# A change to a kernel

A Trainium2 kernel in raw Bass. Each change is traced through the code before it is run; then its result is given, and at the end why.

## The inputs

The reference program's inputs, by name, type and shape:

~~~text
x: float32 [2, 256, 512]
ctx_4096: float32 [2, 512, 512]
mask_1x1xSxS2_ff0: float32 [1, 1, 256, 512]
L0_xattn_x1_scale: float32 [1]
L0_xattn_x1_zp: float32 [1]
L0_xattn_x2_scale: float32 [1]
L0_xattn_x2_zp: float32 [1]
L0_ffn_w1: int32 [5504, 64]
L0_ffn_s1: float32 [11008]
L0_ffn_w2: int32 [5504, 64]
L0_ffn_s2: float32 [11008]
L0_ffn_w3: int32 [5504, 64]
L0_ffn_s3: float32 [11008]
L1_xattn_q_proj_w: float32 [4096, 512]
L1_xattn_k_proj_w: float32 [1024, 512]
L1_xattn_v_proj_w: float32 [1024, 512]
L1_xattn_o_proj_w: float32 [512, 4096]
L1_xattn_q_norm_w: float32 [128]
L1_xattn_k_norm_w: float32 [128]
L1_ffn_gate_w: float32 [8, 512]
L1_ffn_gate_b: float32 [8]
L1_ffn_expert_w: float32 [8, 512, 512]
L1_ffn_expert_b: float32 [8, 512]
~~~

## The kernel

This version passes the check below. Parts that the changes do not touch are left out, as marked.

~~~python
# ... lines 1 to 3 stand in the diff
ALU = mybir.AluOpType
ACT = mybir.ActivationFunctionType
AX = mybir.AxisListType
F32 = mybir.dt.float32
F16 = mybir.dt.float16
BF16 = mybir.dt.bfloat16
I32 = mybir.dt.int32
P = 128
B, S, S2, D = 2, 256, 512, 512
T = B * S // P
C = D // P
KT = S2 // P
HEADS, KV, HD = 32, 8, 128
REP = HEADS // KV
G = KV * B
QT = S // P
# ... lines 20 to 22 left out
EXPERTS = 8
# ... lines 24 to 27 left out
SC_COLS = SC_N8 + STEPS
CROSS_BANKS = [6, 7, 2, 3]
V_BANKS = [[0, 1, 4, 5], [0, 1, 2, 3]]
TURN_BANKS = {1: [6, 7, 4, 5], 2: [4, 5, 6, 7], 3: [4, 5, 6, 7]}
START_PIECES = [[], [], [(2, [0, 1, 2, 3])], [], [(3, [0, 1])], [(3, [2])], [(3, [3])], []]
# ... lines 33 to 38 stand in the diff
MID = 128.0
BIG = 3.0e38
WV, WQ, WO = 4, 6, 14
ITEMS = 30
ITEM = 2048
FFN_INT, FFN_SC = 1024, 1536
def kernel_program(nc, x_in, stream, nat_in, ffn_int, ffn_scale, mask_in, small_in, shift_in, ident_in, bias_in, sort_in, out):
    with ExitStack() as ctx:
        def sem(name):
            return ctx.enter_context(nc.semaphore(name))
        arena = ctx.enter_context(nc.sbuf_tensor("arena", [P, 204 * 256], F32))
        def at(kib, n, dtype):
            words = n if dtype in (F32, I32) else n // 2
            a = arena[:, kib * 256:kib * 256 + words]
            return a if dtype == F32 else a.bitcast(dtype)
        x_res = at(0, T * D, F32).rearrange("p (t d) -> p t d", t=T)
        xn = at(8, T * D, F32).rearrange("p (t d) -> p t d", t=T)
# ... lines 56 to 82 left out
        q1 = at(192, T * D, BF16).rearrange("p (t n) -> p t n", t=T)
# ... lines 84 to 94 left out
        q_all = at(124, 2 * G * REP * S, F16)
# ... lines 96 to 112 left out
        ident_h = at(196, P, F16)
        before = at(197, P, BF16)
        oneT = at(198, T * P, F16)[0:EXPERTS, :].rearrange("e (t n) -> e t n", t=T)
        bias_f = at(200, D, F32)[0:EXPERTS, :]
        bias_hl = [at(202, D, F16)[0:EXPERTS, :], at(203, D, F16)[0:EXPERTS, :]]
        def sb(name, shape, dtype):
            return ctx.enter_context(nc.sbuf_tensor(name, shape, dtype))
        ident = sb("ident", [P, P], F32)
        ident_b = sb("ident_b", [P, P], BF16)
        ones_b = sb("ones_b", [P, P], BF16)
        small = sb("small", [P, 56], F32)
        shift = sb("shift", [P, 6], I32)
        eps = sb("eps", [P, 1], F32)
        eps_q = sb("eps_q", [P, 1], F32)
        cst = sb("cst", [P, 12], F32)
        gate_hi = sb("gate_hi", [P, C * EXPERTS], F16)
        gate_lo = sb("gate_lo", [P, C * EXPERTS], F16)
        ln_st = sb("ln_st", [P, T, 6], F32)
        ln_mv = sb("ln_mv", [P, T, 2], F32)
        ln_sd = sb("ln_sd", [P, T], F32)
        ln_r = sb("ln_r", [P, T], F32)
        row_sum = sb("row_sum", [P, T], F32)
        row_term = sb("row_term", [P, T], F32)
        table = sb("table", [P, 2], F32)
        sumsq = sb("sumsq", [P, 2, REP], F32)
# ... lines 138 to 150 stand in the diff
        starts = at(151, EXPERTS + 1, F32)
        passed = at(152, EXPERTS - 1, F32)
        step_e = at(153, STEPS, F32)
        step_key = at(154, STEPS, F32)
        tile_key = at(155, T, F32)
# ... lines 156 to 158 left out
        bank = [ctx.enter_context(nc.psum_tensor(f"bank{i}", [P, 512], F32)) for i in range(8)]
# ... lines 160 to 217 left out
        h_cut_hi = sem("h_cut_hi")
        h_cut_lo = sem("h_cut_lo")
        ffn_tile = sem("ffn_tile")
        ffn_out = sem("ffn_out")
        scored = sem("scored")
# ... lines 223 to 229 stand in the diff
        pv_done = sem("pv_done")
        o_hi = sem("o_hi")
        o_lo = sem("o_lo")
        o_group = sem("o_group")
        o_out = sem("o_out")
# ... lines 235 to 257 left out
        def wait(eng, s, count):
            if not (isinstance(count, int) and count <= 0):
                eng.wait_ge(s, count)
        def chunks(a):
            return a.rearrange("p (c n) -> p c n", c=C)
        def q_part(g, lo, at_, n):
            return q_all[:, bass.ds(g * (2 * REP * S) + lo * (REP * S) + at_, n)]
# ... lines 265 to 271 left out
        def _(sp):
            def load_item(r, slot):
                sp.wait_ge(cut_lo, 2 * C if isinstance(r, int) and r < 4 else C * (r - 1))
                sp.dma_start(ring[:, slot, :], stream[r]).then_inc(ring_in[slot], 16)
            def load_ffn(j, par):
                wait(sp, w2_scaled, j - 1)
# ... lines 278 to 285 left out
            sp.dma_start(ident[:], ident_in).then_inc(const_in, 16)
# ... lines 287 to 295 left out
            with sp.Fori(1, HT // 2) as m:
# ... lines 297 to 320 left out
            def turn_p(g, par, u):
                if u % 4 == 0:
                    wait(sp, pv_done, 2 * g + u // 4 - 3)
# ... lines 324 to 330 left out
            for u in range(4):
                sp.wait_ge(p_landed[u], 16 * G)
            load_item(WO + 1, 1)
            sp.wait_ge(pv_done, 2 * G - 3)
            load_item(WO + 2, 0)
            sp.wait_ge(masked, 8 * G)
            sp.wait_ge(pv_done, 2 * G)
# ... lines 338 to 348 left out
        def _(pool):
# ... lines 350 to 356 left out
            for t in range(T):
                then(nc.gpsimd.tensor_scalar(xn[:, t, :], x_res[:, t, :], ln_mv[:, t, 0:1], ln_r[:, t:t + 1],
                                             ALU.subtract, ALU.mult))
                nc.gpsimd.tensor_scalar(xn[:, t, :], xn[:, t, :], cst[:, 0:1], small[:, 1:2],
                                        ALU.mult, ALU.add).then_inc(x_scaled, 1)
# ... lines 362 to 402 left out
            for t in range(T):
                pool.wait_ge(xn_hi_cut, t + 1)
                nc.gpsimd.tensor_tensor(xn_lo[:, t, :], xn[:, t, :], xn_hi[:, t, :], ALU.subtract).then_inc(
                    xn_lo_cut, 1)
        @block.scalar
        def _(act):
            def cut(r, par, target, scale, pieces=range(C)):
                for p in pieces:
                    if p == 0:
                        act.wait_ge(ring_in[par], 8 * (r - par))
                    nc.scalar.activation(target[:, p, :], chunks(ring[:, par, :])[:, p, :], ACT.Copy,
                                         scale=scale).then_inc(cut_hi, 1)
            def layer_norm_std(stage, t0, t1):
                act.wait_ge(ln_stats, T * stage + t1)
                nc.scalar.activation(ln_sd[:, t0:t1], ln_mv[:, t0:t1, 1], ACT.Sqrt, bias=eps[:]).then_inc(ln_std, 1)
            def turned_x(stage, tiles=range(T)):
                for t in tiles:
                    act.wait_ge(xT_turned, T * (stage - 1) + t + 1)
                    nc.scalar.activation(xT_hi[:, :, t * P:(t + 1) * P],
                                         bank[TURN_BANKS[stage][t]][:].rearrange("p (c n) -> p c n", c=C),
                                         ACT.Copy).then_inc(xT_cut_hi, 1)
            def norm_square(n, par, square, source, bias=eps, scale=1.0 / HD):
                act.wait_ge(n_proj, n + 1)
                wait(act, n_inv, n - 1)
                for h in range(REP):
                    nc.scalar.activation(square[:, h * HD:(h + 1) * HD], source[:, h * HD:(h + 1) * HD],
                                         ACT.Square, scale=1.0 / W_SCALE,
                                         accum_out=sumsq[:, par, h:h + 1]).then_inc(n_square, 1)
                act.wait_ge(n_square, REP * (n + 1))
                nc.scalar.activation(rms[:, par, :], sumsq[:, par, :], ACT.Sqrt, bias=bias[:],
                                     scale=scale).then_inc(n_rms, 1)
            def norm_hi(n, par, target, weight):
                act.wait_ge(n_turned, n + 1)
                nc.scalar.activation(target, bank[2 + par][:].rearrange("p (h n) -> p h n", h=REP), ACT.Copy,
                                     scale=weight).then_inc(n_hi, 1)
            def first_cut(p):
                act.wait_ge(start_in[p], 32)
                for r in range(2):
                    nc.scalar.activation(cut_target(r)[0][:, p, :], chunks(ring[:, r, :])[:, p, :], ACT.Copy,
                                         scale=[1.0, W_SCALE][r]).then_inc(cut_hi, 1)
# ... lines 443 to 454 left out
            def v_cut_piece(i):
                piece = bass.ds(i * 512, 512)
                nc.scalar.activation(wv_flat[0][:, piece], ring_flat[:, piece], ACT.Copy,
                                     scale=W_SCALE).then_inc(cut_hi, 1)
# ... lines 459 to 478 left out
            nc.scalar.activation(gate_hi[:], small[:, 24:56], ACT.Copy, scale=W_SCALE).then_inc(cst_ready, 1)
            def v_step(half, i, par):
# ... lines 481 to 483 left out
                nc.scalar.activation(v_hi[:, REP * half:REP * half + REP, bass.ds(i * P, P)],
                                     bank[V_BANKS[half][par]][:].rearrange("p (h n) -> p h n", h=REP), ACT.Copy,
                                     scale=1.0 / W_SCALE).then_inc(v_cut_hi, 1)
# ... lines 487 to 491 left out
            def w13_floats(j, par):
                act.wait_ge(w13_nibbles, j + 1)
                wait(act, w13_cut_lo, j - 1)
                nc.scalar.activation(w13_f[par], nib[:, 0:1024], ACT.Copy).then_inc(w13_float, 1)
            def w2_floats(j, par):
                act.wait_ge(w2_nibbles, j + 1)
                wait(act, w2_cut_lo, j - 1)
                nc.scalar.activation(w2_f[par], nib[:, 1024:1536], ACT.Copy).then_inc(w2_float, 1)
            def w13_hi_part(j, par):
                act.wait_ge(w13_scaled, j + 1)
                wait(act, ab_done, j - 1)
                nc.scalar.activation(w13_hi[par], w13_f[par], ACT.Copy, scale=W_SCALE).then_inc(w13_cut_hi, 1)
            def w2_hi_part(j, par):
                act.wait_ge(w2_scaled, j + 1)
                wait(act, ffn_tile, j - 1)
                nc.scalar.activation(w2_hi[par], w2_f[par], ACT.Copy, scale=W_SCALE).then_inc(w2_cut_hi, 1)
            def weights_in(j, par):
                if not (isinstance(j, int) and not 0 <= j + 2 < HT):
                    w2_floats(j + 2, par)
                if not (isinstance(j, int) and j + 3 >= HT):
                    w13_floats(j + 3, 1 - par)
            def weights_cut(j, par):
                if not (isinstance(j, int) and not 0 <= j + 2 < HT):
                    w13_hi_part(j + 2, par)
                if not (isinstance(j, int) and not 0 <= j + 1 < HT):
# ... lines 517 to 527 left out
            def q_cut(kv, par, pieces=range(C)):
                if 0 in pieces and not (isinstance(kv, int) and kv < 2):
                    act.wait_ge(n_proj, 16 + 4 * kv - 4)
                cut(WQ + kv, par, chunks(wq_hi[par]), W_SCALE, pieces)
            def ffn_step(j, par):
                weights_in(j, par)
                act.wait_ge(ab_done, j + 1)
                wait(act, h_ready, j - 1)
                nc.scalar.activation(xn[:, par, :], bank[2 * par][:], ACT.Silu, scale=1.0 / W_SCALE).then_inc(silu_a, 1)
                act.wait_ge(h_ready, j + 1)
                wait(act, ffn_tile, j - 1)
                nc.scalar.activation(h_hi[par], xn[:, 2 + par, :], ACT.Copy).then_inc(h_cut_hi, 1)
# ... lines 540 to 542 left out
            with act.Fori(1, 4) as m:
# ... lines 544 to 551 left out
            def o_cut(kv, par, pieces=range(C)):
                wait(act, o_group, kv - 1)
                first = isinstance(kv, int) and kv < 2
                cut(WO + kv if first else 2 * kv + 13, par if first else 1, chunks(wo_hi[par]), W_SCALE, pieces)
            def q_group(kv, par):
                for t in range(T):
                    if isinstance(kv, int) and kv + 1 >= KV:
                        o_cut(0, 0, Q_PIECES[t])
                    elif not (isinstance(kv, int) and kv == 0):
                        q_cut(kv + 1, 1 - par, Q_PIECES[t])
                    if not (isinstance(kv, int) and kv == 0 and t < 2):
# ... lines 563 to 570 left out
            q_group(1, 1)
            with act.Fori(1, 3) as m:
                q_group(2 * m, 0)
                q_group(2 * m + 1, 1)
            q_group(6, 0)
# ... lines 576 to 586 stand in the diff
                        act.wait_ge(cut_lo, C * WO)
# ... lines 588 to 604 stand in the diff
            with act.Fori(2, G) as g:
                for u in range(8):
                    attend(g, u)
            p_hi_part(G - 1, 7)
# ... lines 609 to 618 stand in the diff
            with act.Fori(1, KV // 2) as m:
                e_cut(2 * m - 2, 4 * m + 12, 0)
                o_cut(2 * m, 0)
                e_cut(2 * m - 1, 4 * m + 14, 0)
                o_cut(2 * m + 1, 1)
            e_cut(EXPERTS - 2, ITEMS - 2, 0)
            e_cut(EXPERTS - 1, ITEMS - 1, 1)
            def xn_hi_part(t):
                act.wait_ge(xn_ready, 2 * T + t + 1)
                nc.scalar.activation(xn_hi[:, t, :], xn[:, t, :], ACT.Copy).then_inc(xn_hi_cut, 1)
# ... lines 629 to 639 left out
            for c in range(C):
                act.wait_ge(sort_hi, c + 1)
                nc.scalar.activation(xs_hi[:, c, :], bank[4 + c][:], ACT.Copy).then_inc(xs_hi_ready, 1)
            for t in range(T):
                act.wait_ge(perm_turned, t + 1)
                nc.scalar.activation(permT[:, t, :], bank[4 + t][:].bitcast(F16)[:, 0:512], ACT.Copy).then_inc(
                    permT_ready, 1)
            for t in range(T):
                act.wait_ge(e_added, EXPERTS + t)
                nc.scalar.activation(ys_hi[:, t, :], ys[:, t * D:(t + 1) * D], ACT.Copy).then_inc(ys_hi_cut, 1)
        @block.vector
        def _(dve):
# ... lines 652 to 656 left out
            def cut(c, par, hi, lo, scale, pieces=range(C)):
                for p in pieces:
                    dve.wait_ge(cut_hi, C * c + p + 1)
                    nc.vector.scalar_tensor_tensor(lo[:, p, :], chunks(ring[:, par, :])[:, p, :], scale,
# ... lines 661 to 664 left out
            def layer_norm_out(stage, t):
                dve.wait_ge(ln_std, 1 + T * (stage - 1) + t + 1)
                then(nc.vector.reciprocal(ln_r[:, t:t + 1], ln_sd[:, t:t + 1]))
                nc.vector.tensor_scalar(xn[:, t, :], x_res[:, t, :], ln_mv[:, t, 0:1], ln_r[:, t:t + 1],
# ... lines 669 to 675 left out
            def norm_scale(n, par, unit, source):
                dve.wait_ge(n_rms, n + 1)
                nc.vector.reciprocal(inv_rms[:, par, :], rms[:, par, :]).then_inc(n_inv, 1)
                dve.wait_ge(n_inv, n + 1)
                if unit is k_unit:
                    wait(dve, n_turned, n - 1)
                else:
                    wait(dve, q_cut_lo, n - 17)
                nc.vector.scalar_tensor_tensor(
                    unit[:, par, :].rearrange("p (h n) -> p h n", h=REP),
                    source[:].rearrange("p (h n) -> p h n", h=REP), 1.0 / W_SCALE,
                    inv_rms[:, par, :].unsqueeze(2).broadcast_to([P, REP, HD]), ALU.mult,
# ... lines 688 to 705 left out
            def k_step(half, i, par):
                norm_scale(8 * half + i, par, k_unit, bank[par])
                if not (isinstance(i, int) and i < 2):
# ... lines 709 to 716 left out
            def quantise_tokens(t):
                dve.wait_ge(x_scaled, t + 1)
                then(nc.vector.tensor_scalar(xn[:, t, :], xn[:, t, :], 255.0, 0.0, ALU.min, ALU.max))
                then(nc.vector.tensor_scalar(q1[:, t, :], xn[:, t, :], ROUND, ROUND + MID, ALU.add,
                                             ALU.subtract))
                nc.vector.tensor_reduce(row_sum[:, t:t + 1], q1[:, t, :], AX.X, ALU.add).then_inc(q1_ready, 1)
            def quantise_context(b):
                dve.wait_ge(nat_scaled, b + 1)
                nc.vector.tensor_scalar(q2[:, b, :, :], chunks(nat[:, b, :]), ROUND, ROUND + MID,
                                        ALU.add, ALU.subtract).then_inc(q2_ready, 1)
            def turned_q1(t):
                dve.wait_ge(q1_turned, t + 1)
                nc.vector.tensor_copy(q1T[:, :, t * P:(t + 1) * P],
                                      bank[6 + t % 2][:].bitcast(BF16)[:, 0:KT * P].rearrange(
                                          "p (k n) -> p k n", k=KT)).then_inc(q1T_ready, 1)
            def constants_and_stats():
                dve.wait_ge(const_in, 48)
                nc.vector.tensor_copy(ident_b[:], ident[:])
                then(nc.vector.reciprocal(cst[:, 0:1], small[:, 0:1]))
                nc.vector.reciprocal(cst[:, 1:2], small[:, 2:3])
                nc.vector.tensor_tensor(cst[:, 2:3], small[:, 0:1], small[:, 2:3], ALU.mult)
                nc.vector.tensor_scalar(cst[:, 3:4], small[:, 1:2], -1.0, MID, ALU.mult, ALU.add)
                then(nc.vector.tensor_scalar(cst[:, 4:5], small[:, 3:4], -1.0, MID, ALU.mult, ALU.add))
                then(nc.vector.tensor_tensor(cst[:, 5:6], cst[:, 3:4], cst[:, 4:5], ALU.mult))
                then(nc.vector.tensor_scalar(cst[:, 5:6], cst[:, 5:6], float(S2), None, ALU.mult))
                then(nc.vector.tensor_scalar(cst[:, 10:11], small[:, 4:5], float(HD) ** -0.25, None, ALU.mult))
# ... lines 743 to 745 left out
            def first_rstd():
                dve.wait_ge(ln_std, 1)
                then(nc.vector.reciprocal(ln_r[:], ln_sd[:]))
                then(nc.vector.tensor_tensor(first[:], ln_r[:], ln_r[:], ALU.mult))
                then(nc.vector.scalar_tensor_tensor(first[:], ln_mv[:, :, 1], eps[:], first[:], ALU.add, ALU.mult))
                then(nc.vector.tensor_scalar(first[:], first[:], -0.5, 1.5, ALU.mult, ALU.add))
                nc.vector.tensor_tensor(ln_r[:], ln_r[:], first[:], ALU.mult).then_inc(ln_rstd, 1)
# ... lines 753 to 771 left out
            with dve.Fori(1, 3) as m:
# ... lines 773 to 793 left out
            then(nc.vector.tensor_scalar(row_term[:], row_sum[:], cst[:, 4:5], cst[:, 5:6], ALU.mult, ALU.add))
# ... lines 795 to 797 left out
            for t in range(T + 1):
                if t < T:
                    dve.wait_ge(cross_done, t + 1)
                    ins = nc.vector.scalar_tensor_tensor(cross[:, t % 2, :], bank[CROSS_BANKS[t]][:],
                                                         row_term[:, t:t + 1], col_term[:, t // QT, :],
                                                         ALU.add, ALU.add)
# ... lines 804 to 811 left out
            def unpack_w13(j, par):
                dve.wait_ge(ffn_in[par], 16 * (j + 2 - par))
                wait(dve, w13_float, j)
# ... lines 815 to 820 left out
            def unpack_w2(j, par):
                wait(dve, w2_float, j)
# ... lines 823 to 858 left out
            def ffn_step(j, par):
                weights_in(j, par)
                dve.wait_ge(silu_a, j + 1)
                wait(dve, h_cut_lo, j - 1)
                nc.vector.scalar_tensor_tensor(xn[:, 2 + par, :], xn[:, par, :], 1.0 / W_SCALE,
                                               bank[2 * par + 1][:], ALU.mult, ALU.mult).then_inc(h_ready, 1)
                dve.wait_ge(h_cut_hi, j + 1)
                nc.vector.tensor_tensor(h_lo[par], xn[:, 2 + par, :], h_hi[par], ALU.subtract).then_inc(h_cut_lo, 1)
# ... lines 867 to 869 left out
            with dve.Fori(1, 4) as m:
# ... lines 871 to 876 left out
            def q_norm(kv, t):
                m = 4 * kv + t
                norm_scale(16 + m, t % 2, xn[:, 0:2, :], bank[Q_BANKS[t]])
                dve.wait_ge(n_unit, 16 + m + 1)
                wait(dve, q_landed[t], 16 * kv)
                nc.vector.tensor_scalar(q_nat[t][:, 0:D], xn[:, t % 2, :], 1.0, None, ALU.mult).then_inc(q_cut_hi, 1)
            def residual(stage, done, banks, scale):
                lag = 1 if stage == 2 else 2
                for t in range(T + lag):
                    if t < T:
                        dve.wait_ge(done, t + 1)
                        then(nc.vector.scalar_tensor_tensor(x_res[:, t, :], banks[t][:], scale, x_res[:, t, :],
                                                            ALU.mult, ALU.add))
# ... lines 890 to 898 left out
            def o_cut(kv, par, pieces=range(C)):
                first = isinstance(kv, int) and kv < 2
                cut(WO + kv if first else 2 * kv + 13, par if first else 1, chunks(wo_hi[par]),
                    chunks(wo_lo[par]), W_SCALE, pieces)
            def q_group(kv, par):
                for t in range(T):
                    if isinstance(kv, int) and kv + 1 >= KV:
                        o_cut(0, 0, Q_PIECES[t])
                    elif not (isinstance(kv, int) and kv == 0):
                        q_cut(kv + 1, 1 - par, Q_PIECES[t])
                    if not (isinstance(kv, int) and kv == 0 and t < 2):
                        q_norm(kv, t)
            q_group(0, 0)
            q_group(1, 1)
            with dve.Fori(1, 3) as m:
                q_group(2 * m, 0)
# ... lines 915 to 962 stand in the diff
            dve.wait_ge(pv_done, 2 * G)
            with dve.Fori(1, KV // 2) as m:
                e_cut(2 * m - 2, 4 * m + 12, 0)
                o_cut(2 * m, 0)
# ... lines 967 to 978 left out
            nc.vector.tensor_copy(ident_h, ident[:])
            residual(3, o_out, bank[0:4], 1.0 / (W_SCALE * O_SCALE))
            def over(a, shape):
                return a.broadcast_to(shape)
# ... lines 983 to 986 left out
            then(nc.vector.scalar_tensor_tensor(lg[:], bank[0][:, 0:T * EXPERTS].rearrange("p (t e) -> p t e", t=T),
                                                1.0 / W_SCALE, over(gate_bias.unsqueeze(1), te), ALU.mult, ALU.add))
            then(nc.vector.tensor_reduce(top[:], lg[:], AX.X, ALU.max))
            then(nc.vector.tensor_tensor(cand[:], lg[:], over(top[:].unsqueeze(2), te), ALU.is_lt))
            then(nc.vector.scalar_tensor_tensor(cand[:], cand[:], float(EXPERTS), over(index.unsqueeze(1), te),
                                                ALU.mult, ALU.add))
            then(nc.vector.tensor_reduce(first[:], cand[:], AX.X, ALU.min))
            chosen_of = over(first[:].unsqueeze(2), te)
            then(nc.vector.tensor_tensor(onehot[:], over(index.unsqueeze(1), te), chosen_of, ALU.is_equal))
            nc.vector.tensor_copy(choice_b, onehot[:])
            nc.vector.tensor_tensor(below, over(iota[:, 0:EXPERTS + 1].unsqueeze(1), [P, T, EXPERTS + 1]),
                                    over(first[:].unsqueeze(2), [P, T, EXPERTS + 1]), ALU.is_gt).then_inc(chosen, 1)
            dve.wait_ge(counted, 1)
            counts = bank[1][:, 0:T * EXPERTS].rearrange("p (t e) -> p t e", t=T)
            then(nc.vector.tensor_tensor(cand[:], onehot[:], counts, ALU.mult))
            nc.vector.tensor_copy(starts, bank[1][:, T * EXPERTS:T * EXPERTS + EXPERTS + 1])
            then(nc.vector.tensor_reduce(place, cand[:], AX.X, ALU.add))
# ... lines 1004 to 1014 left out
            then(nc.vector.tensor_reduce(passed, c73, AX.X, ALU.add))
            then(nc.vector.tensor_tensor(passed, passed, index[:, 0:EXPERTS - 1], ALU.add))
# ... lines 1017 to 1020 left out
            then(nc.vector.tensor_reduce(step_e, ce, AX.X, ALU.add))
            nc.vector.tensor_copy(step_e_int, step_e).then_inc(steps_ready, 1)
            then(nc.vector.scalar_tensor_tensor(step_key, step_e, -7.0, sort_c[:, SC_N8:SC_N8 + STEPS],
                                                ALU.mult, ALU.add))
# ... lines 1025 to 1028 left out
            then(nc.vector.tensor_reduce(tile_key, ct, AX.X, ALU.add))
            then(nc.vector.tensor_tensor(tile_key, tile_key, sort_c[:, SC_TILE8:SC_TILE8 + T], ALU.add))
# ... lines 1031 to 1045 left out
            for n in range(STEPS):
# ... lines 1047 to 1050 left out
                wait(dve, e_added, n)
                nc.vector.scalar_tensor_tensor(rows, bank[n % 4][:], step_mask[:, n:n + 1], rows, ALU.mult,
                                               ALU.add).then_inc(e_added, 1)
# ... lines 1054 to 1056 left out
            for t in range(T):
                dve.wait_ge(moe_out, t + 1)
                nc.vector.tensor_tensor(x_res[:, t, :], bank[4 + t][:], x_res[:, t, :], ALU.add).then_inc(result, 1)
        @block.tensor
        def _(pe):
            def three(out_ap, pairs, start=True, stop=True):
                n = 0
                for (w_hi, w_lo), (m_hi, m_lo) in pairs:
                    for w, m in ((w_hi, m_hi), (w_hi, m_lo), (w_lo, m_hi)):
                        mm = nc.tensor.matmul(out_ap, w, m, start=start and n == 0,
                                              stop=stop and n == 3 * len(pairs) - 1, skip_group_check=True)
                        n += 1
                return mm
            def turn_x(stage, tiles=range(T)):
                for t in tiles:
                    pe.wait_ge(xn_ready, T * (stage - 1) + t + 1)
                    for c in range(C):
                        mm = nc.tensor.transpose(bank[TURN_BANKS[stage][t]][:, c * P:(c + 1) * P], xn[:, t, c * P:(c + 1) * P],
                                                 ident[:])
                    mm.then_inc(xT_turned, 1)
            def norm_turn(n, par, unit):
                pe.wait_ge(n_unit, n + 1)
                wait(pe, n_lo, n - 1)
                for h in range(REP):
                    mm = nc.tensor.transpose(bank[2 + par][:, h * HD:(h + 1) * HD],
                                             unit[:, par, h * HD:(h + 1) * HD], ident[:])
                mm.then_inc(n_turned, 1)
# ... lines 1084 to 1088 left out
            def k_step(half, i, par):
                n = 8 * half + i
                wait(pe, n_unit, n - 1)
                if isinstance(n, int) and n == 0:
                    for c in range(C):
                        pe.wait_ge(cut_lo, 2 * (c + 1))
                        mm = three(bank[0][:], [((cT_hi[:, c, 0:P], cT_lo[:, c, 0:P]),
# ... lines 1096 to 1098 left out
                    mm.then_inc(n_proj, 1)
                else:
                    kv_project(i, par, half, wk_hi, wk_lo).then_inc(n_proj, 1)
                if not (isinstance(n, int) and n < 2):
# ... lines 1103 to 1108 left out
            with pe.Fori(2, 4) as m:
# ... lines 1110 to 1112 left out
            with pe.Fori(0, 4) as m:
# ... lines 1114 to 1116 left out
            def v_step(half, i, par):
                n = 8 * half + i
                wait(pe, v_cut_lo, n - 3)
                kv_project(i, V_BANKS[half][par], half, wv_hi, wv_lo).then_inc(v_proj, 1)
            def turn_q1(t):
                pe.wait_ge(q1_ready, t + 1)
                wait(pe, q1T_ready, t - 1)
                for c in range(KT):
                    mm = nc.tensor.transpose(bank[6 + t % 2][:].bitcast(BF16)[:, c * P:(c + 1) * P],
                                             q1[:, t, c * P:(c + 1) * P], ident_b[:])
                mm.then_inc(q1_turned, 1)
            def sum_columns(b):
                pe.wait_ge(q2_ready, b + 1)
                for c in range(KT):
                    mm = nc.tensor.matmul(bank[4 + b][:], ones_b[:], q2[:, b, c, :], start=(c == 0),
                                          stop=(c == KT - 1))
                mm.then_inc(col_sum, 1)
            turn_q1(0)
# ... lines 1135 to 1145 left out
            for t in range(T):
                for c in range(KT):
                    mm = nc.tensor.matmul(bank[CROSS_BANKS[t]][:], q1T[:, c, t * P:(t + 1) * P], q2[:, t // QT, c, :],
                                          start=(c == 0), stop=(c == KT - 1))
                mm.then_inc(cross_done, 1)
# ... lines 1151 to 1160 left out
            with pe.Fori(0, 2) as m:
                for u in range(4):
                    v_step(1, 4 * m + u, u)
            def ffn_ab(j, par):
                pe.wait_ge(w13_cut_lo, j + 1)
                wait(pe, h_ready, j - 1)
                for mat in range(2):
                    mm = three(bank[2 * par + mat][:],
# ... lines 1169 to 1171 left out
                mm.then_inc(ab_done, 1)
            def ffn_down(j, par, start=False, stop=False):
                pe.wait_ge(h_cut_lo, j + 1)
                pe.wait_ge(w2_cut_lo, j + 1)
                for t in range(T):
                    tok = slice(t * P, (t + 1) * P)
                    mm = three(bank[4 + t][:], [((h_hi[par][:, tok], h_lo[par][:, tok]), (w2_hi[par], w2_lo[par]))],
                               start=start, stop=stop)
                    if stop:
                        mm.then_inc(ffn_out, 1)
                if not stop:
                    mm.then_inc(ffn_tile, 1)
# ... lines 1184 to 1189 left out
            with pe.Fori(1, HT // 2) as m:
# ... lines 1191 to 1197 left out
            def token_unit(where, t, w_hi, w_lo, stage=None):
                tok = slice(t * P, (t + 1) * P)
                for c in range(C):
                    if c == C // 2 and stage and t + 1 < T:
                        turn_x(stage, [t + 1])
                    mm = three(where[:], [((xT_hi[:, c, tok], xT_lo[:, c, tok]),
                                           (w_hi[:, c * 512:(c + 1) * 512], w_lo[:, c * 512:(c + 1) * 512]))],
                               start=(c == 0), stop=(c == C - 1))
                return mm
            def q_group(kv, par):
                pe.wait_ge(cut_lo, C * (WQ + kv + 1))
                for t in range(T):
                    n = 16 + 4 * kv + t
                    start = isinstance(kv, int) and kv == 0
                    if start:
                        pe.wait_ge(xT_cut_lo, T + t + 1)
                    wait(pe, n_unit, n - 3)
# ... lines 1215 to 1218 left out
            with pe.Fori(1, KV // 2) as m:
                q_group(2 * m, 0)
                q_group(2 * m + 1, 1)
            def score(g, u):
                wait(pe, masked, 8 * g + u - 3)
                at_ = u // 2 * S + u % 2 * P
                three(bank[u % 4][:], [((q_part(g, 0, at_, P), q_part(g, 1, at_, P)),
                                        (kT_flat[0][:, bass.ds(g * S2, S2)],
                                         kT_flat[1][:, bass.ds(g * S2, S2)]))]).then_inc(scored, 1)
            def values(g, par, pair, c):
                turned = pT[2 * par + pair]
                if c == 0:
                    for u in range(4 * pair, 4 * pair + 4):
                        pe.wait_ge(p_landed[u], 16 * (g + 1))
                    wait(pe, o_lo, 2 * g + pair - 1)
                off = g * S2 + c * P
                mm = three(bank[6 + pair][:], [((v_flat[0][:, bass.ds(off, P)], v_flat[1][:, bass.ds(off, P)]),
                                                (turned[:, c, :], turned[:, KT + c, :]))],
# ... lines 1237 to 1244 stand in the diff
                    values(g - 2, par, 1, u)
            for t in range(T):
                pe.wait_ge(q_landed[t], 16)
            for u in range(8):
                if u < 4:
                    pe.wait_ge(n_unit, 16 + T * KV - 3 + u)
                attend(0, 0, u)
            for u in range(8):
                attend(1, 1, u)
            for t in range(T):
                pe.wait_ge(q_landed[t], 16 * KV)
            with pe.Fori(1, G // 2) as m:
                for par in range(2):
# ... lines 1258 to 1263 stand in the diff
                pe.wait_ge(o_lo, 4 * kv + 4)
                pe.wait_ge(cut_lo, C * (WO + 1 if isinstance(kv, int) and kv == 0 else 2 * kv + 14))
                for t in range(T):
                    pairs = []
                    for h in range(REP):
                        g, at_ = 2 * kv + t // QT, h * S + (t % QT) * P
                        pairs.append(((q_part(g, 0, at_, P), q_part(g, 1, at_, P)),
                                      (wo_hi[par][:, h * D:(h + 1) * D], wo_lo[par][:, h * D:(h + 1) * D])))
                    if stop and t == T - 1:
# ... lines 1273 to 1275 left out
                        mm = three(bank[t][:], pairs[2:], start=False, stop=True)
                    else:
                        mm = three(bank[t][:], pairs, start=start, stop=stop)
                    if stop:
                        mm.then_inc(o_out, 1)
                if not stop:
                    mm.then_inc(o_group, 1)
            pe.wait_ge(masked, 8 * G)
            o_step(0, 0, start=True)
            o_step(1, 1)
            with pe.Fori(1, KV // 2 - 1) as m:
# ... lines 1287 to 1306 left out
            for t in range(T):
                mm = nc.tensor.matmul(bank[1][:, T * EXPERTS:T * EXPERTS + EXPERTS + 1], ones_b[:], below[:, t, :],
                                      start=(t == 0), stop=(t == T - 1), skip_group_check=True)
            mm.then_inc(counted, 1)
            for t in range(T):
                mm = nc.tensor.transpose(bank[2][0:EXPERTS, t * P:(t + 1) * P], onehot[:, t, :], ident[:])
            mm.then_inc(choice_turned, 1)
            for part, done, where in ((xn_hi, sort_hi, 4), (xn_lo, sort_lo, 0)):
                for c in range(C):
# ... lines 1316 to 1318 left out
                    for t in range(T):
# ... lines 1320 to 1322 left out
                        mm = nc.tensor.matmul(bank[where + c][:], part[:, t, c * P:(c + 1) * P], perm[:, t, :],
                                              start=(t == 0), stop=(t == T - 1))
                    mm.then_inc(done, 1)
            for t in range(T):
                pe.wait_ge(xs_hi_ready, t + 1)
                for i in range(T):
                    mm = nc.tensor.transpose(bank[4 + t][:].bitcast(F16)[:, i * P:(i + 1) * P],
                                             perm[:, t, i * P:(i + 1) * P], ident_h)
                mm.then_inc(perm_turned, 1)
# ... lines 1332 to 1334 left out
            for n in range(STEPS):
                e = nc.values_load(step_e_int[0:1, n:n + 1], engines=(mybir.EngineType.PE,),
                                   min_val=max(0, n - T + 1), max_val=min(EXPERTS - 1, n))
                wait(pe, e_added, n - 3)
# ... lines 1339 to 1347 left out
            for i in range(T):
                pe.wait_ge(ys_lo_cut, i + 1)
                for t in range(T):
                    for part in (ys_hi, ys_lo):
                        last = i == T - 1 and part is ys_lo
                        mm = nc.tensor.matmul(bank[4 + t][:], permT[:, t, i * P:(i + 1) * P], part[:, i, :],
                                              start=False, stop=last, skip_group_check=True)
                    if last:
                        mm.then_inc(moe_out, 1)
# ... lines 1357 to 1425 left out
~~~

## The check

Each version is built for the chip and then run in the instruction-level simulator with its race detector on. The run must end, and the outputs must be finite and agree with the reference within bounds. A version can fail by a data race, a semaphore race, a deadlock, NaN or inf, wrong values, a read of memory that it has not written, or a refusal by the build. The simulator fills memory that was never written with NaN and refuses most reads of bytes that still belong to an earlier tile. The race detector takes semaphore waits and drains, with what follows from them, as order. Queue order serves between TensorE's matmuls and transposes, except in the row-tile case below; on another engine it does not order a compute instruction's write after an earlier compute instruction's read, whatever the distance. It also counts as data races, when nothing orders them, two engines on one PSUM bank and 32-partition quadrant, reads included; two matmuls from different row tiles of one tiling mode into one bank and quadrant; and two Pool instructions in which different Q7 cores both read or both write the same 16 partitions, the cores being counted from each operand's start partition. A wait on an engine's compute instruction covers its earlier compute instructions. Most reads of SBUF or PSUM bytes last written under another tensor's name are refused, padding included.

## Change 1, to the kernel above

~~~diff
--- before.py
+++ after.py
@@ -1,3 +1,4 @@
+import math
 from contextlib import ExitStack
 import concourse.bass as bass
 from concourse import mybir
@@ -33,6 +34,7 @@
 Q_PIECES = [[0, 1], [2], [3], []]
 W_SCALE = 64.0
 P_SCALE = 1024.0
+P_LIFT = math.log(P_SCALE)
 O_SCALE = 16.0
 Q_SCALE = float(HD) ** 0.5
 ROUND = 12582912.0
@@ -138,13 +140,13 @@
         rms = sb("rms", [P, 2, REP], F32)
         inv_rms = sb("inv_rms", [P, 2, REP], F32)
         nmax = sb("nmax", [P, 4], F32)
-        psum_p = sb("psum_p", [P, 4], F32)
-        inv_p = sb("inv_p", [P, 4], F32)
-        lg = sb("lg", [P, T, EXPERTS], F32)
+        lift = sb("lift", [P, 4], F32)
+        psum_p = sb("psum_p", [P, 8], F32)
+        inv_p = sb("inv_p", [P, 8], F32)
+        inv_row = sb("inv_row", [P, 512], F32)
         top = sb("top", [P, T], F32)
-        cand = sb("cand", [P, T, EXPERTS], F32)
         first = sb("first", [P, T], F32)
-        onehot = sb("onehot", [P, T, EXPERTS], F32)
+        lg, cand, onehot = [at(160 + i, T * EXPERTS, F32).rearrange("p (t e) -> p t e", t=T) for i in range(3)]
         choice_b = at(148, T * EXPERTS, BF16).rearrange("p (t e) -> p t e", t=T)
         below = at(149, T * (EXPERTS + 1), BF16).rearrange("p (t e) -> p t e", t=T)
         place = at(150, T, F32)
@@ -223,7 +225,10 @@
         masked = sem("masked")
         exped = sem("exped")
         inverted = sem("inverted")
-        p_ready = sem("p_ready")
+        lifted = sem("lifted")
+        spread = sem("spread")
+        spread_out = sem("spread_out")
+        o_scaled = sem("o_scaled")
         p_landed = [sem(f"p_landed{u}") for u in range(8)]
         p_hi = sem("p_hi")
         p_lo = sem("p_lo")
@@ -576,11 +581,11 @@
             q_group(7, 1)
             nc.scalar.activation(table[:, 1:2], eps[:], ACT.Exp)
             def o_hi_part(g, pair):
-                act.wait_ge(pv_done, 2 * g + pair + 1)
+                act.wait_ge(o_scaled, 2 * g + pair + 1)
                 nc.scalar.activation(q_part(g, 0, pair * 512, 512), bank[6 + pair][:], ACT.Copy,
-                                     scale=O_SCALE / P_SCALE).then_inc(o_hi, 1)
+                                     scale=O_SCALE).then_inc(o_hi, 1)
             def p_hi_part(g, u):
-                act.wait_ge(p_ready, 8 * g + u + 1)
+                act.wait_ge(exped, 8 * g + u + 1)
                 wait(act, p_landed[u], 16 * g)
                 if isinstance(g, int) and g == 0:
                     if u < 4:
@@ -588,17 +593,23 @@
                     else:
                         act.wait_ge(q_landed[u - 4], 16 * KV)
                 nc.scalar.activation(p_nat[u][:, 0:S2], xn[:, (u + 2) % 4, :], ACT.Copy).then_inc(p_hi, 1)
+            def spread_copy(g, pair):
+                act.wait_ge(spread, 2 * g + pair + 1)
+                wait(act, o_scaled, 2 * g + pair)
+                nc.scalar.activation(inv_row[:], bank[4 + pair][:], ACT.Copy).then_inc(spread_out, 1)
             def attend(g, u):
                 k = 8 * g + u
-                act.wait_ge(masked, k + 1)
-                nc.scalar.activation(xn[:, (u + 2) % 4, :], xn[:, (u + 2) % 4, :], ACT.Exp, bias=nmax[:, u % 4:u % 4 + 1],
-                                     scale=-1.0, accum_out=psum_p[:, u % 4:u % 4 + 1]).then_inc(exped, 1)
                 if u:
                     p_hi_part(g, u - 1)
                 elif not (isinstance(g, int) and g == 0):
                     p_hi_part(g - 1, 7)
-                if u % 4 == 0 and not (isinstance(g, int) and g < 2):
+                act.wait_ge(lifted, k + 1)
+                nc.scalar.activation(xn[:, (u + 2) % 4, :], xn[:, (u + 2) % 4, :], ACT.Exp, bias=lift[:, u % 4:u % 4 + 1],
+                                     scale=-1.0, accum_out=psum_p[:, u:u + 1]).then_inc(exped, 1)
+                if u % 4 == 1 and not (isinstance(g, int) and g < 2):
                     o_hi_part(g - 2, u // 4)
+                if u % 4 == 3 and not (isinstance(g, int) and g == 0):
+                    spread_copy(g - 1, u // 4)
             for g in range(2):
                 for u in range(8):
                     attend(g, u)
@@ -609,10 +620,10 @@
             o_hi_part(G - 2, 0)
             o_hi_part(G - 2, 1)
             o_hi_part(G - 1, 0)
+            o_hi_part(G - 1, 1)
             for u in range(4, 8):
                 act.wait_ge(p_landed[u], 16 * G)
             o_cut(1, 1)
-            o_hi_part(G - 1, 1)
             def e_cut(j, r, slot):
                 cut(r, slot, chunks(we_hi[:, bass.ds(j * ITEM, ITEM)]), W_SCALE)
             act.wait_ge(scored, 8 * G)
@@ -915,48 +926,59 @@
                 q_group(2 * m + 1, 1)
             q_group(6, 0)
             q_group(7, 1)
+            def o_scale(g, pair):
+                dve.wait_ge(pv_done, 2 * g + pair + 1)
+                dve.wait_ge(spread_out, 2 * g + pair + 1)
+                nc.vector.tensor_tensor(bank[6 + pair][:], bank[6 + pair][:], inv_row[:],
+                                        ALU.mult).then_inc(o_scaled, 1)
             def o_lo_part(g, pair):
                 dve.wait_ge(o_hi, 2 * g + pair + 1)
                 nc.vector.scalar_tensor_tensor(q_part(g, 1, pair * 512, 512), bank[6 + pair][:],
-                                               O_SCALE / P_SCALE, q_part(g, 0, pair * 512, 512), ALU.mult,
+                                               O_SCALE, q_part(g, 0, pair * 512, 512), ALU.mult,
                                                ALU.subtract).then_inc(o_lo, 1)
-            def invert(k, v):
-                dve.wait_ge(exped, k + 1)
-                nc.vector.reciprocal(inv_p[:, v % 4:v % 4 + 1], psum_p[:, v % 4:v % 4 + 1]).then_inc(inverted, 1)
-            def normalise(k, v):
-                dve.wait_ge(inverted, k + 1)
-                nc.vector.tensor_scalar(xn[:, (v + 2) % 4, :], xn[:, (v + 2) % 4, :], inv_p[:, v % 4:v % 4 + 1],
-                                        P_SCALE, ALU.mult, ALU.mult).then_inc(p_ready, 1)
+            def invert(g, pair):
+                dve.wait_ge(exped, 8 * g + 4 * pair + 4)
+                wait(dve, spread, 2 * g + pair - 1)
+                nc.vector.reciprocal(inv_p[:, 4 * pair:4 * pair + 4], psum_p[:, 4 * pair:4 * pair + 4]).then_inc(
+                    inverted, 1)
             def attend(g, u):
                 k = 8 * g + u
                 first = isinstance(g, int) and g == 0
+                if u % 4 == 0 and not (isinstance(g, int) and g < 2):
+                    o_scale(g - 2, u // 4)
+                if u % 4 == 2 and not (isinstance(g, int) and g < 2):
+                    o_lo_part(g - 2, u // 4)
+                if u == 5:
+                    invert(g, 0)
+                if u == 1 and not first:
+                    invert(g - 1, 1)
                 dve.wait_ge(scored, k + 1)
                 wait(dve, p_lo, k - 3)
                 if first and u == 0:
                     dve.wait_ge(mask_loaded, 16)
                 if first and u in (2, 3):
                     dve.wait_ge(q_cut_lo, T * KV - 3 + u)
-                if not (first and u == 0):
-                    invert(k - 1, u + 7)
                 nc.vector.tensor_tensor_reduce(xn[:, (u + 2) % 4, :], bank[u % 4][:], mask[:, u % 2, :], -1.0, BIG,
                                                ALU.add, ALU.min, nmax[:, u % 4:u % 4 + 1]).then_inc(masked, 1)
-                if not (first and u == 0):
-                    normalise(k - 1, u + 7)
-                if u % 4 == 1 and not (isinstance(g, int) and g < 2):
-                    o_lo_part(g - 2, u // 4)
+                dve.wait_ge(masked, k + 1)
+                nc.vector.tensor_scalar(lift[:, u % 4:u % 4 + 1], nmax[:, u % 4:u % 4 + 1], P_LIFT, None,
+                                        ALU.add).then_inc(lifted, 1)
             for g in range(2):
                 for u in range(8):
                     attend(g, u)
             with dve.Fori(2, G) as g:
                 for u in range(8):
                     attend(g, u)
-            invert(8 * G - 1, 7)
-            normalise(8 * G - 1, 7)
+            o_scale(G - 2, 0)
+            invert(G - 1, 1)
             o_lo_part(G - 2, 0)
+            o_scale(G - 2, 1)
             o_lo_part(G - 2, 1)
+            o_scale(G - 1, 0)
             o_lo_part(G - 1, 0)
+            o_scale(G - 1, 1)
+            o_lo_part(G - 1, 1)
             o_cut(1, 1)
-            o_lo_part(G - 1, 1)
             def e_cut(j, r, slot):
                 cut(r, slot, chunks(we_hi[:, bass.ds(j * ITEM, ITEM)]), chunks(we_lo[:, bass.ds(j * ITEM, ITEM)]),
                     W_SCALE)
@@ -1237,8 +1259,20 @@
                            start=(c == 0), stop=(c == KT - 1))
                 if c == KT - 1:
                     mm.then_inc(pv_done, 1)
+            def spread_sums(g, pair):
+                pe.wait_ge(inverted, 2 * g + pair + 1)
+                wait(pe, spread_out, 2 * g + pair - 1)
+                for j in range(4):
+                    u = 4 * pair + j
+                    mm = nc.tensor.transpose(bank[4 + pair][:, j * P:(j + 1) * P],
+                                             inv_p[:, u:u + 1].broadcast_to([P, P]), ident[:])
+                mm.then_inc(spread, 1)
             def attend(g, par, u):
                 score(g, u)
+                if u == 2 and not (isinstance(g, int) and g == 0):
+                    spread_sums(g - 1, 0)
+                if u == 6 and not (isinstance(g, int) and g == 0):
+                    spread_sums(g - 1, 1)
                 if u >= 4 and not (isinstance(g, int) and g == 0):
                     values(g - 1, 1 - par, 0, u - 4)
                 if u < 4 and not (isinstance(g, int) and g < 2):
@@ -1258,6 +1292,8 @@
                     for u in range(8):
                         attend(2 * m + par, par, u)
             for g, pair in ((G - 2, 1), (G - 1, 0), (G - 1, 1)):
+                if g == G - 1:
+                    spread_sums(g, pair)
                 for c in range(KT):
                     values(g, g % 2, pair, c)
             def o_step(kv, par, start=False, stop=False):
~~~

### Trace

1. Hunks in order.
 - `import math` and `P_LIFT = log(1024)` are added.
 - SBUF: `lift` [P,4] and `inv_row` [P,512] are new, `psum_p` and `inv_p` grow to 8 columns, and `lg`, `cand`, `onehot` move to arena KiB 160, 161, 162.
 - Semaphores: `p_ready` goes; `lifted`, `spread`, `spread_out`, `o_scaled` come.
 - ACT: `o_hi_part` waits on `o_scaled`, `p_hi_part` on `exped`. `spread_copy` copies bank 4+pair to `inv_row`. Exp uses `lift` as bias. `o_hi_part(G - 1, 1)` moves before the `p_landed` waits.
 - DVE: `normalise` goes; `o_scale` works in place on banks 6 and 7; `invert` runs per pair; a `lift` add follows each mask. The tail is rewritten.
 - PE: `spread_sums` transposes a broadcast `inv_p` column into bank 4+pair, inside `attend` and in the tail.

2. Arithmetic. Does delayed normalisation give the same value? Exp yields 1024·e, and `accum_out` sums 1024·Σe. The reciprocal is 1/(1024·Σe), so the product with PV is the true O, scaled by `O_SCALE`. Previously P was lifted by 1024 and divided out by `O_SCALE / P_SCALE`, so the two agree. P tops out near 1024, which fits fp16.

3. Orientation. The transpose input has `in[q, m] = inv[q]`, so the output is `out[m, q] = inv[q]` in columns j*128+q. Bank 6+pair holds head dim by 512 queries, four units of 128. The columns match. The operands are fp32 in SBUF and the output is fp32 in PSUM, legal for TensorE. `o_scale` takes one PSUM input and one SBUF input, within the Trainium skill's PSUM limit of one PSUM tensor input for VectorE.

4. `lift` and `nmax`. The add waits `masked >= k+1`, so the same-engine read is ordered. Is `lift[u%4]` overwritten while Exp k-4 reads it? DVE first waits `p_lo >= k-3`, which covers unit k-4. The Pool line behind `p_lo` is left out, but the subtraction needs `p_hi` of that unit, and `p_hi_part` waits `exped`. That chain also covers `nmax`.

5. `psum_p`. `invert(g,0)` waits `exped >= 8g+4` and sits at DVE (g,5). ACT rewrites column 0 at (g+1,0) after `lifted >= 8g+9`, an instruction later than the inversion. `invert(g,1)` sits at DVE (g+1,1), and column 4 is rewritten after `lifted >= 8g+13`. `inv_p` is rewritten only after `spread >= 2g+pair-1`, which includes the same pair of g-1. Ordered.

6. Banks 4 and 5. `spread_sums(g,pair)` waits `spread_out >= 2g+pair-1`, so ACT's previous copy of that bank is finished. Before the first use, DVE's `invert(0,0)` follows every q normalisation, so old bank readers are behind `inverted`. No collision appears in the printed lines.

7. Banks 6 and 7. `o_scale` waits `pv_done`, ACT reads after `o_scaled`, DVE reads again after `o_hi`, and PE overwrites after `o_lo >= 2g+pair-1`. The four accesses are in a chain.

8. `inv_row` is single. `spread_copy(g,pair)` waits `o_scaled >= 2g+pair`, so the previous multiply is over. Can this hang inside the loop? Middle trip g=5, u=3: `spread_copy(4,0)` needs `o_scaled >= 8`, the last being `o_scale(3,1)`. DVE issues that at (5,4), needing `pv_done >= 8` from PE (5,3) and `spread_out >= 8` from ACT (4,7). DVE reaches (5,4) after mask (5,3), which needs its own score from PE and only older `p_lo`. No circle.
 At u=7, `spread_copy(4,1)` needs `o_scaled >= 9`, that is `o_scale(4,0)` at DVE (6,0). It needs `pv_done >= 9` from PE (5,7) and `spread_out >= 9` from ACT (5,3). Mask (5,7) needs `p_lo` of unit (5,3), whose hi part ACT did at (5,4). No circle.

9. First trips. At g=0 there is no spread copy. At g=1, ACT (1,3) does `spread_copy(0,0)` with `o_scaled >= 0`, skipped by `wait`. ACT (1,7) does `spread_copy(0,1)` and needs `o_scaled >= 1` from DVE (2,0), which is reachable.

10. Last trips, with G = KV*B = 8*2 = 16. ACT's `attend` runs to g=15 and calls `spread_copy(g - 1, u // 4)`: at (15,3) for (14,0) and at (15,7) for (14,1). The latter needs `o_scaled >= 29`, given by DVE's tail `o_scale(G - 2, 0)`. So copies run for g=0..14, two each: `spread_out` ends at 30.

11. Does the ACT tail do (15,0) and (15,1)? After the loop come `p_hi_part(G - 1, 7)` on line 608, then the hunk from old line 609: `o_hi_part(G - 2, 0)`, `(G - 2, 1)`, `(G - 1, 0)`, `(G - 1, 1)`, then the `p_landed` waits and `o_cut(1, 1)`. The lines are contiguous and no `spread_copy` stands there. `spread_out` is a new semaphore, so no untouched line can increment it; its only increment is inside `spread_copy`.

12. Who needs more than 30? PE's tail does call `spread_sums(15,0)` and `(15,1)`, waiting `spread_out >= 29` and 30, both met. DVE's tail calls `o_scale(G - 1, 0)`, with `dve.wait_ge(spread_out, 2 * g + pair + 1)` = 31. The count stays at 30. ACT meanwhile stands at `o_hi_part(15,0)`, waiting `o_scaled >= 31`, whose increment is that same blocked multiply. PE later waits `cut_lo` for `o_cut(1, 1)`, which on DVE stands behind that multiply. All stop.

13. Remaining: `lg`, `cand` and `onehot` in the arena are first written by DVE after attention; what else uses KiB 160 to 162 is left out, and it comes after the stop. The freed and new SBUF bytes net about +1.8 KiB; the total cannot be formed from the printed lines.

14. Weighing. The steady state shows no unordered access. The tail lacks both final spread copies, and the wait for 31 against a final 30 holds on every schedule. The forecast is a hang at the last group's `o_scale`.

Verdict before the run: it deadlocks (chance of passing: 3 in 100).

### Result

The version was refused by the build.

~~~text
AssertionError: ran out of SBUF while allocating tensor inv_row (dt.float32[128, 512]); need 2048B, have 1888B (base=227456, top=229344)
  line 1459, in kernel: kernel_program(nc, *args, out)
  line 146, in kernel_program: inv_row = sb("inv_row", [P, 512], F32)
  line 121, in sb: return ctx.enter_context(nc.sbuf_tensor(name, shape, dtype))
~~~

## Trying a fix

The build refuses `inv_row`: 512 fp32 words need 2048B, while 229344 - 227456 leaves 1888B, 160B short. The change adds this row; moving `lg`, `cand` and `onehot`, 128B each, frees only 384B. More named tensors follow, so trimming 160B is not enough. One repair is to use 2 KiB idle from `spread_copy` to `o_scale`. `q_all` has it: after the scores, the high and low halves of one `(g, pair)` are dead until `o_hi_part` and `o_lo_part` fill them, 1 KiB each. Scores of that pair precede `inverted`. Separately, steps 11 and 12 already show that the ACT tail lacks both G - 1 spread copies: 30 increments against a wait for 31. They are added before their `o_hi_part` calls.

~~~diff
--- before.py
+++ after.py
@@ -144,5 +144,5 @@
         psum_p = sb("psum_p", [P, 8], F32)
         inv_p = sb("inv_p", [P, 8], F32)
-        inv_row = sb("inv_row", [P, 512], F32)
+        inv_row = at(124, G * REP * S, F32)
         top = sb("top", [P, T], F32)
         first = sb("first", [P, T], F32)
@@ -268,4 +268,6 @@
         def q_part(g, lo, at_, n):
             return q_all[:, bass.ds(g * (2 * REP * S) + lo * (REP * S) + at_, n)]
+        def inv_part(g, lo, pair):
+            return inv_row[:, bass.ds(g * (REP * S) + lo * 512 + pair * 256, 256)]
         def cut_target(item):
             if item in (0, 2):
@@ -597,5 +599,8 @@
                 act.wait_ge(spread, 2 * g + pair + 1)
                 wait(act, o_scaled, 2 * g + pair)
-                nc.scalar.activation(inv_row[:], bank[4 + pair][:], ACT.Copy).then_inc(spread_out, 1)
+                for lo in range(2):
+                    ins = nc.scalar.activation(inv_part(g, lo, pair), bank[4 + pair][:, lo * 256:lo * 256 + 256],
+                                               ACT.Copy)
+                ins.then_inc(spread_out, 1)
             def attend(g, u):
                 k = 8 * g + u
@@ -620,5 +625,7 @@
             o_hi_part(G - 2, 0)
             o_hi_part(G - 2, 1)
+            spread_copy(G - 1, 0)
             o_hi_part(G - 1, 0)
+            spread_copy(G - 1, 1)
             o_hi_part(G - 1, 1)
             for u in range(4, 8):
@@ -930,6 +937,9 @@
                 dve.wait_ge(pv_done, 2 * g + pair + 1)
                 dve.wait_ge(spread_out, 2 * g + pair + 1)
-                nc.vector.tensor_tensor(bank[6 + pair][:], bank[6 + pair][:], inv_row[:],
-                                        ALU.mult).then_inc(o_scaled, 1)
+                for lo in range(2):
+                    cols = slice(lo * 256, lo * 256 + 256)
+                    ins = nc.vector.tensor_tensor(bank[6 + pair][:, cols], bank[6 + pair][:, cols],
+                                                  inv_part(g, lo, pair), ALU.mult)
+                ins.then_inc(o_scaled, 1)
             def o_lo_part(g, pair):
                 dve.wait_ge(o_hi, 2 * g + pair + 1)
~~~

The row takes no named SBUF, so the 1888B stay for the remaining small tensors. Its two 1 KiB parts are written after the pair's scores, read before `o_scaled`, and overwritten only behind `o_scaled` and `o_hi`. The tail copies raise `spread_out` to 32, and their waits for `o_scaled` 30 and 31 are reachable. Risks are the left-out users of banks 4 and 5 and of KiB 160 to 162, and faults that the refusal hid. Chance of passing: 76 in 100.

The patched version passed the check.

The run confirms that the row fits in idle `q_all` bytes and that the check finds no race there; the patched version was not run on a chip. The patch cures the shortage and keeps delayed normalisation. It gives up one instruction each for the copy and the multiply, now two halves. `wait(act, o_scaled, 2 * g + pair)` stays, though each pair now has its own place. The two tail copies were not tested alone.

## Why change 1 failed

The message gives the first rule: a named SBUF tensor must fit in what the earlier allocations leave. Before the change there was no such row; `normalise` took each reciprocal as a per-partition scalar. The second rule is in the printed waits: a count that a wait needs must be reached by increments that do not depend on it. Formerly `o_hi_part` waited on `pv_done`, which PE raises for every pair, the last three in its tail.

On a chip. The build refuses this version, so no program exists and nothing reaches a chip.

The trace in hindsight. Step 13 went wrong. It said "the total cannot be formed from the printed lines" and put the growth at "about +1.8 KiB"; it is 1712 B, about 1.67 KiB, before padding. Every tensor up to `inv_row` has a printed shape. The arena takes 204 × 256 × 4 = 208896 B per partition, the named tensors from `ident` through `inv_p` add 1848 B, and the Trainium skill's SBUF page gives a 16 KiB DMA scratch. That leaves at most 229376 − 227128 = 2248 B of the 224 KiB for a 2048 B tensor: at most 200 B of slack before any padding of two dozen tensors, and with `top` and `first` still to come. Such a margin called for a byte count and made a refusal the leading suspicion. Step 13 also left the users of KiB 160 to 162 to the left-out lines, but one of them is printed: `q_all` takes 64 KiB from KiB 124 and so covers them. DVE writes `lg` only after `residual(3, o_out, ...)`, whose waits for `o_out` follow the PE reads of `q_all`; further users may stand in left-out lines.

Steps 10 to 12 found a second fault, later than the build. The recount holds, but that hang was never run by itself: the patched version adds both missing copies together with the space repair, and its run ends. Step 14 ranked this hang first, although a build refusal precedes any run.

To carry over. When a change adds or enlarges a named SBUF tensor and little space is left, add up the arena, every named tensor and the 16 KiB scratch in bytes per partition, and count the padding before trusting a small slack.
